# Re-dividing the layer-2 PSUM banks between the Scalar and Vector engines, with the closing schedule moved to match

A Trainium2 kernel in raw Bass, reviewed for correctness before it was run.

## The reference

~~~python
import numpy as np
import jax
import jax.numpy as jnp
def _softmax(x, axis=-1):
    return jax.nn.softmax(x, axis=axis)
def _gelu(x):
    return jax.nn.gelu(x, approximate=True)
def _silu(x):
    return jax.nn.silu(x)
def _sigmoid(x):
    return jax.nn.sigmoid(x)
def _layernorm(x, axis=-1, eps=1e-05):
    m = jnp.mean(x, axis=axis, keepdims=True)
    v = jnp.var(x, axis=axis, keepdims=True)
    return (x - m) / jnp.sqrt(v + eps)
def _scatter_add(tgt, idx, src, axis=0):
    return tgt.at[idx].add(src)
def _segment_sum(src, seg, n):
    return jax.ops.segment_sum(src, seg, n)
kernel_name = 'mk_dlrm_tower_d1_rec_r8_13831d'
def setup_inputs(seed: int=0):
    np.random.seed(seed)
    _w = jnp.asarray
    def _rec_inputs():
        import jax
        import jax.numpy as jnp
        _tk = jax.random.key(seed)
        dense_ctx = jax.random.normal(jax.random.fold_in(_tk, 190), (512, 16), jnp.float32)
        ids = jnp.stack([jax.random.randint(jax.random.fold_in(_tk, 200 + f), (512,), 0, v, jnp.int32) for f, v in enumerate([125000, 12500, 12500, 1000, 1250, 1000, 1000, 1250, 125000, 1250, 1000, 1250, 12500, 1000, 1250, 12500, 1250, 1250, 125000, 1250, 125000, 1250, 125000, 12500, 12500, 125000, 1000, 1250, 125000, 1250, 12500, 125000, 1250, 125000, 1250, 125000, 125000, 125000, 1250])], axis=1)
        tbl_0 = 0.05 * jax.random.normal(jax.random.fold_in(_tk, 500 + 0), (125000, 16), jnp.float32)
        tbl_1 = 0.05 * jax.random.normal(jax.random.fold_in(_tk, 500 + 1), (12500, 16), jnp.float32)
        tbl_2 = 0.05 * jax.random.normal(jax.random.fold_in(_tk, 500 + 2), (12500, 16), jnp.float32)
        tbl_3 = 0.05 * jax.random.normal(jax.random.fold_in(_tk, 500 + 3), (1000, 16), jnp.float32)
        tbl_4 = 0.05 * jax.random.normal(jax.random.fold_in(_tk, 500 + 4), (1250, 16), jnp.float32)
        tbl_5 = 0.05 * jax.random.normal(jax.random.fold_in(_tk, 500 + 5), (1000, 16), jnp.float32)
        tbl_6 = 0.05 * jax.random.normal(jax.random.fold_in(_tk, 500 + 6), (1000, 16), jnp.float32)
        tbl_7 = 0.05 * jax.random.normal(jax.random.fold_in(_tk, 500 + 7), (1250, 16), jnp.float32)
        tbl_8 = 0.05 * jax.random.normal(jax.random.fold_in(_tk, 500 + 8), (125000, 16), jnp.float32)
        tbl_9 = 0.05 * jax.random.normal(jax.random.fold_in(_tk, 500 + 9), (1250, 16), jnp.float32)
        tbl_10 = 0.05 * jax.random.normal(jax.random.fold_in(_tk, 500 + 10), (1000, 16), jnp.float32)
        tbl_11 = 0.05 * jax.random.normal(jax.random.fold_in(_tk, 500 + 11), (1250, 16), jnp.float32)
        tbl_12 = 0.05 * jax.random.normal(jax.random.fold_in(_tk, 500 + 12), (12500, 16), jnp.float32)
        tbl_13 = 0.05 * jax.random.normal(jax.random.fold_in(_tk, 500 + 13), (1000, 16), jnp.float32)
        tbl_14 = 0.05 * jax.random.normal(jax.random.fold_in(_tk, 500 + 14), (1250, 16), jnp.float32)
        tbl_15 = 0.05 * jax.random.normal(jax.random.fold_in(_tk, 500 + 15), (12500, 16), jnp.float32)
        tbl_16 = 0.05 * jax.random.normal(jax.random.fold_in(_tk, 500 + 16), (1250, 16), jnp.float32)
        tbl_17 = 0.05 * jax.random.normal(jax.random.fold_in(_tk, 500 + 17), (1250, 16), jnp.float32)
        tbl_18 = 0.05 * jax.random.normal(jax.random.fold_in(_tk, 500 + 18), (125000, 16), jnp.float32)
        tbl_19 = 0.05 * jax.random.normal(jax.random.fold_in(_tk, 500 + 19), (1250, 16), jnp.float32)
        tbl_20 = 0.05 * jax.random.normal(jax.random.fold_in(_tk, 500 + 20), (125000, 16), jnp.float32)
        tbl_21 = 0.05 * jax.random.normal(jax.random.fold_in(_tk, 500 + 21), (1250, 16), jnp.float32)
        tbl_22 = 0.05 * jax.random.normal(jax.random.fold_in(_tk, 500 + 22), (125000, 16), jnp.float32)
        tbl_23 = 0.05 * jax.random.normal(jax.random.fold_in(_tk, 500 + 23), (12500, 16), jnp.float32)
        tbl_24 = 0.05 * jax.random.normal(jax.random.fold_in(_tk, 500 + 24), (12500, 16), jnp.float32)
        tbl_25 = 0.05 * jax.random.normal(jax.random.fold_in(_tk, 500 + 25), (125000, 16), jnp.float32)
        tbl_26 = 0.05 * jax.random.normal(jax.random.fold_in(_tk, 500 + 26), (1000, 16), jnp.float32)
        tbl_27 = 0.05 * jax.random.normal(jax.random.fold_in(_tk, 500 + 27), (1250, 16), jnp.float32)
        tbl_28 = 0.05 * jax.random.normal(jax.random.fold_in(_tk, 500 + 28), (125000, 16), jnp.float32)
        tbl_29 = 0.05 * jax.random.normal(jax.random.fold_in(_tk, 500 + 29), (1250, 16), jnp.float32)
        tbl_30 = 0.05 * jax.random.normal(jax.random.fold_in(_tk, 500 + 30), (12500, 16), jnp.float32)
        tbl_31 = 0.05 * jax.random.normal(jax.random.fold_in(_tk, 500 + 31), (125000, 16), jnp.float32)
        tbl_32 = 0.05 * jax.random.normal(jax.random.fold_in(_tk, 500 + 32), (1250, 16), jnp.float32)
        tbl_33 = 0.05 * jax.random.normal(jax.random.fold_in(_tk, 500 + 33), (125000, 16), jnp.float32)
        tbl_34 = 0.05 * jax.random.normal(jax.random.fold_in(_tk, 500 + 34), (1250, 16), jnp.float32)
        tbl_35 = 0.05 * jax.random.normal(jax.random.fold_in(_tk, 500 + 35), (125000, 16), jnp.float32)
        tbl_36 = 0.05 * jax.random.normal(jax.random.fold_in(_tk, 500 + 36), (125000, 16), jnp.float32)
        tbl_37 = 0.05 * jax.random.normal(jax.random.fold_in(_tk, 500 + 37), (125000, 16), jnp.float32)
        tbl_38 = 0.05 * jax.random.normal(jax.random.fold_in(_tk, 500 + 38), (1250, 16), jnp.float32)
        _rk = jax.random.fold_in(_tk, 7)
        W_top1 = 0.05 * jax.random.normal(jax.random.fold_in(_tk, 801), (400, 512), jnp.float32)
        W_top2 = 0.0441942 * jax.random.normal(jax.random.fold_in(_tk, 802), (512, 256), jnp.float32)
        W_top3 = 0.0625 * jax.random.normal(jax.random.fold_in(_tk, 803), (256, 1), jnp.float32)
        b_top1 = jnp.zeros((512,), jnp.float32)
        b_top2 = jnp.zeros((256,), jnp.float32)
        return (dense_ctx, ids, tbl_0, tbl_1, tbl_2, tbl_3, tbl_4, tbl_5, tbl_6, tbl_7, tbl_8, tbl_9, tbl_10, tbl_11, tbl_12, tbl_13, tbl_14, tbl_15, tbl_16, tbl_17, tbl_18, tbl_19, tbl_20, tbl_21, tbl_22, tbl_23, tbl_24, tbl_25, tbl_26, tbl_27, tbl_28, tbl_29, tbl_30, tbl_31, tbl_32, tbl_33, tbl_34, tbl_35, tbl_36, tbl_37, tbl_38, W_top1, b_top1, W_top2, b_top2, W_top3)
    dense_ctx, ids, tbl_0, tbl_1, tbl_2, tbl_3, tbl_4, tbl_5, tbl_6, tbl_7, tbl_8, tbl_9, tbl_10, tbl_11, tbl_12, tbl_13, tbl_14, tbl_15, tbl_16, tbl_17, tbl_18, tbl_19, tbl_20, tbl_21, tbl_22, tbl_23, tbl_24, tbl_25, tbl_26, tbl_27, tbl_28, tbl_29, tbl_30, tbl_31, tbl_32, tbl_33, tbl_34, tbl_35, tbl_36, tbl_37, tbl_38, W_top1, b_top1, W_top2, b_top2, W_top3 = _rec_inputs()
    def _L0_rec_setup():
        import jax, jax.numpy as jnp
        import numpy as np
        B, F0, D = (256, 39, 16)
        CROSS = [128, 128, 128]
        key = jax.random.key(seed)
        k0, k1, k2, k3 = jax.random.split(key, 4)
        inputs = jax.random.normal(k0, (B, F0, D), dtype=jnp.float32)
        f0 = jax.random.normal(k1, (F0 * F0, CROSS[0]), dtype=jnp.float32) * 0.05
        f1 = jax.random.normal(k2, (CROSS[0] * F0, CROSS[1]), dtype=jnp.float32) * 0.05
        f2 = jax.random.normal(k3, (CROSS[1] * F0, CROSS[2]), dtype=jnp.float32) * 0.05
        return {'inputs': inputs, 'f0': f0, 'f1': f1, 'f2': f2}
    _L0_rec_all = _L0_rec_setup()
    _L0_rec_in = {k: v for k, v in _L0_rec_all.items() if k in ('f0', 'f1', 'f2')}
    del _L0_rec_all
    return {'dense_ctx': dense_ctx, 'ids': ids, 'tbl_0': tbl_0, 'tbl_1': tbl_1, 'tbl_2': tbl_2, 'tbl_3': tbl_3, 'tbl_4': tbl_4, 'tbl_5': tbl_5, 'tbl_6': tbl_6, 'tbl_7': tbl_7, 'tbl_8': tbl_8, 'tbl_9': tbl_9, 'tbl_10': tbl_10, 'tbl_11': tbl_11, 'tbl_12': tbl_12, 'tbl_13': tbl_13, 'tbl_14': tbl_14, 'tbl_15': tbl_15, 'tbl_16': tbl_16, 'tbl_17': tbl_17, 'tbl_18': tbl_18, 'tbl_19': tbl_19, 'tbl_20': tbl_20, 'tbl_21': tbl_21, 'tbl_22': tbl_22, 'tbl_23': tbl_23, 'tbl_24': tbl_24, 'tbl_25': tbl_25, 'tbl_26': tbl_26, 'tbl_27': tbl_27, 'tbl_28': tbl_28, 'tbl_29': tbl_29, 'tbl_30': tbl_30, 'tbl_31': tbl_31, 'tbl_32': tbl_32, 'tbl_33': tbl_33, 'tbl_34': tbl_34, 'tbl_35': tbl_35, 'tbl_36': tbl_36, 'tbl_37': tbl_37, 'tbl_38': tbl_38, 'W_top1': W_top1, 'b_top1': b_top1, 'W_top2': W_top2, 'b_top2': b_top2, 'W_top3': W_top3, 'L0_rec_f0': _L0_rec_in['f0'], 'L0_rec_f1': _L0_rec_in['f1'], 'L0_rec_f2': _L0_rec_in['f2']}
def reference(dense_ctx, ids, tbl_0, tbl_1, tbl_2, tbl_3, tbl_4, tbl_5, tbl_6, tbl_7, tbl_8, tbl_9, tbl_10, tbl_11, tbl_12, tbl_13, tbl_14, tbl_15, tbl_16, tbl_17, tbl_18, tbl_19, tbl_20, tbl_21, tbl_22, tbl_23, tbl_24, tbl_25, tbl_26, tbl_27, tbl_28, tbl_29, tbl_30, tbl_31, tbl_32, tbl_33, tbl_34, tbl_35, tbl_36, tbl_37, tbl_38, W_top1, b_top1, W_top2, b_top2, W_top3, L0_rec_f0, L0_rec_f1, L0_rec_f2):
    import jax
    import jax.numpy as jnp
    def _L0_rec_ref(inputs, f0, f1, f2):
        import jax, jax.numpy as jnp
        import numpy as np
        B, F0, D = (256, 39, 16)
        CROSS = [128, 128, 128]
        filters = [f0, f1, f2]
        x0 = inputs
        xk = inputs
        outs = []
        for W in filters:
            b, f, d = x0.shape
            g = xk.shape[1]
            z = jnp.einsum('bfd,bgd->bfgd', x0, xk).reshape(b, f * g, d)
            cur = jnp.einsum('bpd,pm->bmd', z, W)
            outs.append(cur)
            xk = cur
        result = jnp.concatenate(outs, axis=1)
        return jnp.sum(result, axis=-1)
    e = jnp.stack([tbl_0[ids[:, 0]], tbl_1[ids[:, 1]], tbl_2[ids[:, 2]], tbl_3[ids[:, 3]], tbl_4[ids[:, 4]], tbl_5[ids[:, 5]], tbl_6[ids[:, 6]], tbl_7[ids[:, 7]], tbl_8[ids[:, 8]], tbl_9[ids[:, 9]], tbl_10[ids[:, 10]], tbl_11[ids[:, 11]], tbl_12[ids[:, 12]], tbl_13[ids[:, 13]], tbl_14[ids[:, 14]], tbl_15[ids[:, 15]], tbl_16[ids[:, 16]], tbl_17[ids[:, 17]], tbl_18[ids[:, 18]], tbl_19[ids[:, 19]], tbl_20[ids[:, 20]], tbl_21[ids[:, 21]], tbl_22[ids[:, 22]], tbl_23[ids[:, 23]], tbl_24[ids[:, 24]], tbl_25[ids[:, 25]], tbl_26[ids[:, 26]], tbl_27[ids[:, 27]], tbl_28[ids[:, 28]], tbl_29[ids[:, 29]], tbl_30[ids[:, 30]], tbl_31[ids[:, 31]], tbl_32[ids[:, 32]], tbl_33[ids[:, 33]], tbl_34[ids[:, 34]], tbl_35[ids[:, 35]], tbl_36[ids[:, 36]], tbl_37[ids[:, 37]], tbl_38[ids[:, 38]]], axis=1)
    z = _L0_rec_ref(e, L0_rec_f0, L0_rec_f1, L0_rec_f2)
    z = z.reshape(z.shape[0], -1)
    h = jnp.concatenate([z, dense_ctx], axis=1)
    h = jnp.maximum(h @ W_top1 + b_top1, 0.0)
    h = jnp.maximum(h @ W_top2 + b_top2, 0.0)
    y = h @ W_top3
    return y
_drawn_inputs = setup_inputs
def setup_inputs(seed=0):
    import zlib
    import numpy as np
    out = dict(_drawn_inputs(seed))
    spreads = {'b_top1': (0.0, 0.606), 'b_top2': (0.0, 0.277)}
    factors = {'tbl_0': 4.509,
     'tbl_1': 5.386,
     'tbl_2': 4.883,
     'tbl_3': 4.85,
     'tbl_4': 4.601,
     'tbl_5': 5.189,
     'tbl_6': 4.726,
     'tbl_7': 5.001,
     'tbl_8': 4.654,
     'tbl_9': 4.774,
     'tbl_10': 4.887,
     'tbl_11': 4.596,
     'tbl_12': 4.591,
     'tbl_13': 4.516,
     'tbl_14': 4.54,
     'tbl_15': 4.704,
     'tbl_16': 5.168,
     'tbl_17': 4.831,
     'tbl_18': 5.114,
     'tbl_19': 5.088,
     'tbl_20': 4.816,
     'tbl_21': 4.712,
     'tbl_22': 4.611,
     'tbl_23': 4.922,
     'tbl_24': 4.428,
     'tbl_25': 4.716,
     'tbl_26': 4.528,
     'tbl_27': 5.025,
     'tbl_28': 4.306,
     'tbl_29': 4.847,
     'tbl_30': 5.014,
     'tbl_31': 4.45,
     'tbl_32': 5.172,
     'tbl_33': 4.855,
     'tbl_34': 4.718,
     'tbl_35': 4.548,
     'tbl_36': 4.839,
     'tbl_37': 5.321,
     'tbl_38': 4.76,
     'L0_rec_f1': 5.068,
     'L0_rec_f2': 8.0}
    for name, (base, spread) in spreads.items():
        noise = np.random.default_rng([zlib.crc32(name.encode()), seed]).standard_normal(out[name].shape)
        drawn = base * np.exp(spread * noise) if base else spread * noise
        out[name] = jnp.asarray(drawn.astype(out[name].dtype))
    for name, factor in factors.items():
        out[name] = (out[name] * factor).astype(out[name].dtype)
    return out
~~~

## The kernel before

This version passed the check below.

~~~python
from contextlib import ExitStack
import concourse.bass as bass
from concourse import mybir
F32 = mybir.dt.float32
F32R = mybir.dt.float32r
I32 = mybir.dt.int32
ALU = mybir.AluOpType
ACT = mybir.ActivationFunctionType
AX = mybir.AxisListType
P = 128
F = 39
D = 16
B = 512
M = 128
TB = P // D
NT = B // TB
GT = 4
NG = NT // GT
BT = B // P
SHIFTS = (F + 1) // 2
EXT = F + SHIFTS - 1
JC = 3
KC = JC * F
NC1 = -(-SHIFTS // JC)
KLAST = SHIFTS * F - (NC1 - 1) * KC
BANK = 512
FB = BANK // M
NB = -(-F // FB)
RING = 4
ACT_BANKS = (1, 3, 5, 7, 8)
POOL_SUMS = 3
DVE_BANKS = tuple(b for b in range(NB) if b not in ACT_BANKS)
NA = len(ACT_BANKS)
DVE_ADDS = NA - POOL_SUMS + 1
FG = F + 1
L1_AHEAD = 2
DEPTH = L1_AHEAD * GT + 1
H1, H2 = 512, 256
NDENSE = 16
BATCH = NT // BT
GATHERS = 3
CHUNK_AT = {(0, 7): 0, (1, 1): 1, (1, 6): 2, (2, 1): 3, (2, 6): 4, (3, 1): 5, (3, 6): 6, (3, 9): 7}
PAIRS_EARLY = (None, 1, 3, 5)
PAIRS_LATE = (0, 2, 4, 6)
GRAM_AFTER = 9
COPY_CUR1 = 2
CLOSE_AFTER = ((0, 1), (2,), (3,), (4,), ())
def fields(b):
    return range(b * FB, min(F, (b + 1) * FB))
DVE_PER_TILE = sum(len(fields(b)) for b in DVE_BANKS)
def dve_products_through(b):
    return sum(len(fields(x)) for x in DVE_BANKS if x <= b)
def cin_tower(nc, ids, tables, w0a, w0b, f1, f2, dense_t, w_top1, b_top1, w_top2, b_top2, w_top3,
              consts, scratch, y):
    with ExitStack() as ctx:
        def sb(name, shape, dt=F32):
            return ctx.enter_context(nc.sbuf_tensor(name, shape, dt))
        def ps(name, shape):
            return ctx.enter_context(nc.psum_tensor(name, shape, F32))
        def sem(name):
            return ctx.enter_context(nc.semaphore(name))
        idx = sb("idx", [P, BT, F], I32)
        one = sb("one", [P, 1])
        idx_batch = sb("idx_batch", [P, F], I32)
        looked = sb("looked", [P, F, D])
        ext = sb("ext", [P, D, EXT])
        const_sb = sb("const_sb", [P, P + TB])
        identity = const_sb[:, 0:P]
        same_sample = const_sb[:, P:P + TB]
        ws = sb("ws", [KC, NC1, M])
        w1_hi = sb("w1_hi", [P, F * M], F32R)
        w1_lo = sb("w1_lo", [P, F * M], F32R)
        w2 = sb("w2", [P, F, M])
        wt3 = sb("wt3", [P, H2 // P])
        bt1 = sb("bt1", [P, H1 // P])
        bt2 = sb("bt2", [P, H2 // P])
        e_pairs = sb("e_pairs", [P, GT, EXT])
        e_tile = sb("e_tile", [P, GT, EXT])
        pair_prod = sb("pair_prod", [P, 2, GT, KC])
        z = sb("z", [KC, 2, GT * P])
        cur1 = sb("cur1", [P, GT * P])
        cur1_hi = sb("cur1_hi", [P, GT, P], F32R)
        cur1_lo = sb("cur1_lo", [P, GT, P], F32R)
        act_prod = sb("act_prod", [P, NA, BANK])
        act_sum = sb("act_sum", [P, BANK])
        pool_sum = sb("pool_sum", [P, 2, BANK])
        dve_acc = sb("dve_acc", [P, 2, FB, M])
        dve_fold = sb("dve_fold", [P, FB // 2, M])
        cur2 = sb("cur2", [P, 2, M])
        e_block = sb("e_block", [P, 2, FG, TB])
        gram = sb("gram", [P, FG, B])
        w1_raw = gram[:, 0:-(-F * M // B), :].rearrange("p a b -> p (a b)")[:, 0:F * M]
        z1 = sb("z1", [P, B])
        ws_b = gram[0:KC, 32:34, :].rearrange("p a b -> p (a b)")[:, 0:NC1 * M]
        wt1 = sb("wt1", [P, 3, H1])
        wt1_dense = sb("wt1_dense", [NDENSE, H1])
        wt2 = sb("wt2", [P, H1 // P, H2])
        dense = sb("dense", [NDENSE, B])
        h1 = act_prod[:, 0:H1 // P, :]
        h2 = dve_acc[:, :, :, :].rearrange("p c j m -> p c (j m)")
        z3 = act_sum
        y_sb = pool_sum[0:1, 0, :]
        l2 = [ps(f"l2_{r}", [P, BANK]) for r in range(RING)]
        xp = [ps(f"xp_{r}", [P, BANK]) for r in range(2)]
        l1 = ps("l1", [P, BANK])
        gm = ps("gm", [P, BANK])
        ids_in = sem("ids_in")
        consts_in = sem("consts_in")
        w0_in = sem("w0_in")
        w1_in = sem("w1_in")
        w2_in = sem("w2_in")
        top_in = sem("top_in")
        one_made = sem("one_made")
        idx_copied = sem("idx_copied")
        gathered = sem("gathered")
        ext_main = sem("ext_main")
        ext_made = sem("ext_made")
        scratch_written = sem("scratch_written")
        e_pairs_in = sem("e_pairs_in")
        e_tile_in = [sem(f"e_tile_in_{q}") for q in range(GT)]
        ws_made = sem("ws_made")
        w1_hi_made = sem("w1_hi_made")
        w1_lo_made = sem("w1_lo_made")
        block_ones = sem("block_ones")
        pairs_made = sem("pairs_made")
        transposed = sem("transposed")
        z_copied = sem("z_copied")
        layer1_chunks = sem("layer1_chunks")
        cur1_copied = sem("cur1_copied")
        z1_made = sem("z1_made")
        hi_made = sem("hi_made")
        lo_made = sem("lo_made")
        layer2_bank = sem("layer2_bank")
        act_products = sem("act_products")
        dve_products = sem("dve_products")
        pool_adds = sem("pool_adds")
        dve_adds = sem("dve_adds")
        dve_folds = sem("dve_folds")
        cur2_made = sem("cur2_made")
        block_made = sem("block_made")
        gram_done = sem("gram_done")
        gram_copied = sem("gram_copied")
        z3_done = sem("z3_done")
        z3_copied = sem("z3_copied")
        top1_done = sem("top1_done")
        h1_made = sem("h1_made")
        top2_done = sem("top2_done")
        h2_made = sem("h2_made")
        top3_done = sem("top3_done")
        y_copied = sem("y_copied")
        y_out = sem("y_out")
        block = ctx.enter_context(nc.Block())
        def wait(eng, s, value):
            if not (isinstance(value, int) and value <= 0):
                eng.wait_ge(s, value)
        def groups(eng, body):
            first, last = 1, NG - 3
            for i in range(first):
                body(i, lambda n: n < NT)
            with eng.Fori(first, last) as i:
                body(i, lambda n: True)
            for i in range(last, NG):
                body(i, lambda n: n < NT)
        def slots_before(group, c):
            return group * NC1 + (c - 1 if c >= 2 else -1 if c == 1 else 0)
        def chunk_shifts(c):
            return min(JC, SHIFTS - c * JC)
        def wait_then(eng, s, value):
            eng.wait_ge(ids_in, 16)
            wait(eng, s, value)
        def batches(eng, body):
            for m in range(BATCH):
                body(m, m, 0)
            with eng.Fori(1, BT - 1) as t:
                for s in range(BATCH):
                    body(t * BATCH + s, s, t)
            for m in range((BT - 1) * BATCH, NT + DEPTH):
                body(m, m % BATCH, BT - 1)
        scratch_rows = scratch.rearrange("b (d f) -> (b d) f", f=EXT)
        @block.sync
        def _(sp):
            sp.dma_start(idx[:, :, :], ids.rearrange("(t p) f -> p t f", p=P)).then_inc(ids_in, 16)
            sp.dma_start(w1_raw.rearrange("g (f h) -> g f h", h=M),
                         f1.rearrange("(f g) h -> g f h", g=M)).then_inc(w1_in, 16)
            sp.dma_start(w2[:, :, :], f2.rearrange("(f h) m -> h f m", h=M)).then_inc(w2_in, 16)
            def write_batch(t):
                wait_then(sp, ext_made, t + 1)
                sp.dma_start(scratch[bass.ds(t * P, P), :],
                             ext[:, :, :].rearrange("p d f -> p (d f)")).then_inc(scratch_written, 16)
            group_rows = scratch_rows.rearrange("(g t p) f -> g p t f", t=GT, p=P)
            def load_pairs(group):
                sp.dma_start(e_pairs[:, :, :], group_rows[bass.ds(group, 1), :, :, :]
                             .rearrange("a p t f -> (a p) t f")).then_inc(e_pairs_in, 16)
            def load_tile(n, q):
                sp.dma_start(e_tile[:, q, :], scratch_rows[bass.ds(n * P, P), :]).then_inc(e_tile_in[q], 16)
            def loads(m, s, batch):
                n = m - DEPTH
                if not isinstance(m, int) or 0 <= n < NT - GT:
                    wait_then(sp, cur2_made, n + 1)
                    load_tile(n + GT, (s - DEPTH) % GT)
                if s % GT == GT - 1 and (not isinstance(m, int) or m < NT - GT):
                    if s == BATCH - 1:
                        write_batch(batch + 1)
                        sp.wait_ge(scratch_written, 16 * (batch + 2))
                    group = batch * (BATCH // GT) + s // GT + 1
                    wait_then(sp, pairs_made, group * NC1)
                    load_pairs(group)
            write_batch(0)
            sp.wait_ge(scratch_written, 16)
            load_pairs(0)
            for n in range(GT):
                load_tile(n, n)
            batches(sp, loads)
            sp.wait_ge(y_copied, 1)
            sp.dma_start(y.rearrange("b o -> o b"), y_sb).then_inc(y_out, 16)
            sp.wait_ge(y_out, 16)
        @block.gpsimd
        def _(pool):
            pool.wait_ge(ids_in, 16)
            def take_indices(t):
                wait_then(pool, ext_made, t)
                nc.gpsimd.tensor_copy(idx_batch[:, :], idx[:, bass.ds(t, 1), :]
                                      .rearrange("p a f -> p (a f)")).then_inc(idx_copied, 1)
                pool.wait_ge(idx_copied, t + 1)
            def gather(f):
                nc.gpsimd.indirect_dma_start(
                    out=looked[:, f, :], out_offset=None, in_=tables[f],
                    in_offset=bass.IndirectOffsetOnAxis(ap=idx_batch[:, f:f + 1], axis=0),
                ).then_inc(gathered, 16)
            def extend(t):
                pool.wait_ge(gathered, (t + 1) * 16 * F)
                wait(pool, scratch_written, t * 16)
                for made, cols, n in ((ext_main, slice(0, F), F), (ext_made, slice(F, EXT), EXT - F)):
                    if made is ext_made:
                        pool.wait_ge(ext_main, t + 1)
                    nc.gpsimd.tensor_tensor(ext[:, :, cols], looked[:, 0:n, :].rearrange("p f d -> p d f"),
                                            one[:, :].unsqueeze(2).to_broadcast([P, D, n]),
                                            ALU.mult).then_inc(made, 1)
            def make_pairs(group, c):
                if c == 0:
                    pool.wait_ge(e_pairs_in, 16 * (group + 1))
                wait(pool, transposed, slots_before(group, c))
                kc = chunk_shifts(c)
                e = e_pairs[:, :, :]
                row = list(e.ap[0])
                nc.gpsimd.tensor_tensor(
                    pair_prod[:, c % 2, :, 0:kc * F].rearrange("p t (k f) -> p t k f", f=F),
                    bass.AP(e.tensor, e.offset, [row, [EXT, GT], [0, kc], [1, F]]),
                    bass.AP(e.tensor, e.offset + c * JC, [row, [EXT, GT], [1, kc], [1, F]]),
                    ALU.mult).then_inc(pairs_made, 1)
            def make_block(n, par, q, uses):
                pool.wait_ge(e_tile_in[q], 16 * uses)
                wait(pool, gram_done, n - 1)
                if isinstance(n, int) and n < 2:
                    pool.wait_ge(block_ones, 2)
                nc.gpsimd.tensor_tensor(
                    e_block[:, par, 0:F, :],
                    e_tile[:, q, 0:F].unsqueeze(2).to_broadcast([P, F, TB]),
                    same_sample.unsqueeze(1).to_broadcast([P, F, TB]),
                    ALU.mult).then_inc(block_made, 1)
            def sum_act(n, par, a):
                adds = POOL_SUMS - 1
                pool.wait_ge(act_products, n * NA + a + 2)
                wait(pool, pool_adds, n * adds + a)
                if a == adds - 1:
                    wait(pool, dve_adds, (n - 1) * DVE_ADDS)
                nc.gpsimd.tensor_tensor(pool_sum[:, par, :] if a == adds - 1 else act_sum[:, :],
                                        act_sum[:, :] if a else act_prod[:, 0, :],
                                        act_prod[:, a + 1, :], ALU.add).then_inc(pool_adds, 1)
            take_indices(0)
            nc.gpsimd.memset(one[:, :], 1.0).then_inc(one_made, 1)
            for f in range(F):
                gather(f)
            pool.wait_ge(one_made, 1)
            extend(0)
            def body(m, s, batch):
                n = m - DEPTH
                real = not isinstance(m, int)
                more = real or batch < BT - 1
                if more and s == 0:
                    take_indices(batch + 1)
                gathers = list(range(s * GATHERS, min(F, (s + 1) * GATHERS))) if more else []
                if more and s == BATCH - 2:
                    extend(batch + 1)
                if real or n >= 0:
                    uses = batch * (BATCH // GT) + (s - DEPTH) // GT + 1
                    if not real and m >= NT:
                        uses += BATCH // GT
                    par, q = (s - DEPTH) % 2, (s - DEPTH) % GT
                    make_block(n, par, q, uses)
                if gathers:
                    gather(gathers.pop(0))
                group = batch * (BATCH // GT) + s // GT
                if (real or m < NT) and PAIRS_EARLY[s % GT] is not None:
                    make_pairs(group, PAIRS_EARLY[s % GT])
                if real or n >= 0:
                    for a in range(POOL_SUMS - 1):
                        sum_act(n, par, a)
                        if gathers:
                            gather(gathers.pop(0))
                for f in gathers:
                    gather(f)
                if real or m < NT:
                    make_pairs(group, PAIRS_LATE[s % GT])
            batches(pool, body)
        @block.scalar
        def _(act):
            act.dma_start(const_sb[:, :], consts).then_inc(consts_in, 16)
            act.dma_start(ws[:, :, :], w0a).then_inc(w0_in, 16)
            act.dma_start(ws_b, w0b.rearrange("p c m -> p (c m)")).then_inc(w0_in, 16)
            act.dma_start(wt1[:, :, :], w_top1[0:3 * M, :].rearrange("(c p) n -> p c n", p=P)).then_inc(top_in, 16)
            act.dma_start(wt1_dense[:, :], w_top1[3 * M:, :]).then_inc(top_in, 16)
            act.dma_start(wt2[:, :, :], w_top2.rearrange("(c p) n -> p c n", p=P)).then_inc(top_in, 16)
            act.dma_start(dense[:, :], dense_t).then_inc(top_in, 16)
            act.dma_start(wt3[:, :], w_top3).then_inc(top_in, 16)
            act.dma_start(bt1[:, :], b_top1).then_inc(top_in, 16)
            act.dma_start(bt2[:, :], b_top2).then_inc(top_in, 16)
            act.wait_ge(w1_in, 16)
            nc.scalar.copy(w1_hi[:, :], w1_raw).then_inc(w1_hi_made, 1)
            def copy_z(group, c):
                wait(act, layer1_chunks, slots_before(group, c))
                act.wait_ge(transposed, group * NC1 + c + 1)
                k = chunk_shifts(c) * F
                nc.scalar.copy(z[0:k, c % 2, :], xp[c % 2][0:k, :]).then_inc(z_copied, 1)
            def copy_cur1(group):
                act.wait_ge(layer1_chunks, (group + 1) * NC1)
                wait(act, lo_made, GT * group)
                wait(act, z1_made, group)
                nc.scalar.copy(cur1[:, :], l1[:, :]).then_inc(cur1_copied, 1)
            for c in range(NC1):
                copy_z(0, c)
            copy_cur1(0)
            def copy_gram(n):
                act.wait_ge(gram_done, n + 1)
                if isinstance(n, int) and n == 0:
                    act.wait_ge(w1_lo_made, 1)
                nc.scalar.copy(gram[:, :, bass.ds(n * TB, TB)],
                               gm[:, 0:FG * TB].rearrange("p (f b) -> p f b", b=TB)).then_inc(gram_copied, 1)
            def body(i, there):
                for q in range(GT):
                    n = i * GT + q
                    act.wait_ge(e_tile_in[q], 16 * (i + 1))
                    first = isinstance(n, int) and n == 0
                    second_group = list(range(NC1)) if first else []
                    for r, b in enumerate(ACT_BANKS):
                        while second_group and second_group[0] < b:
                            copy_z(1, second_group.pop(0))
                        act.wait_ge(layer2_bank, n * NB + b + 1)
                        if r < POOL_SUMS:
                            wait(act, pool_adds, (n - 1) * (POOL_SUMS - 1) + max(r, 1))
                        else:
                            wait(act, dve_adds, (n - 1) * DVE_ADDS + r - POOL_SUMS + 1)
                        for j, f in enumerate(fields(b)):
                            last = nc.scalar.activation(act_prod[:, r, j * M:(j + 1) * M],
                                                        l2[(q * NB + b) % RING][:, j * M:(j + 1) * M],
                                                        ACT.Copy, scale=e_tile[:, q, f:f + 1])
                        last.then_inc(act_products, 1)
                        if r == (NA - 1 if first else COPY_CUR1) and q == 0 and there(n + GT):
                            copy_cur1(i + 1)
                        for at, c in CHUNK_AT.items():
                            if (c < NC1 and at[0] == q and (r == 0 or at[1] > ACT_BANKS[r - 1])
                                    and at[1] <= b and there(n + L1_AHEAD * GT)):
                                copy_z(i + L1_AHEAD, c)
                    if not (isinstance(n, int) and n == 0):
                        copy_gram(n - 1)
            groups(act, body)
            copy_gram(NT - 1)
            act.wait_ge(z3_done, 1)
            nc.scalar.copy(z3[:, :], gm[:, :]).then_inc(z3_copied, 1)
            for c in range(H1 // P):
                act.wait_ge(top1_done, c + 1)
                nc.scalar.activation(h1[:, c, :], l2[c][:, :], ACT.Relu, bias=bt1[:, c:c + 1]).then_inc(h1_made, 1)
            for c in range(H2 // P):
                act.wait_ge(top2_done, c + 1)
                nc.scalar.activation(h2[:, c, :], xp[c][:, :], ACT.Relu, bias=bt2[:, c:c + 1]).then_inc(h2_made, 1)
            act.wait_ge(top3_done, 1)
            nc.scalar.copy(y_sb, l1[0:1, :]).then_inc(y_copied, 1)
        @block.vector
        def _(dve):
            dve.wait_ge(w0_in, 32)
            nc.vector.tensor_tensor(ws[:, :, :].rearrange("p c m -> p (c m)"),
                                    ws[:, :, :].rearrange("p c m -> p (c m)"), ws_b,
                                    ALU.add).then_inc(ws_made, 1)
            dve.wait_ge(consts_in, 16)
            for par in range(2):
                nc.vector.tensor_copy(e_block[:, par, F, :], same_sample).then_inc(block_ones, 1)
            dve.wait_ge(w1_hi_made, 1)
            nc.vector.tensor_tensor(w1_lo[:, :], w1_raw, w1_hi[:, :].bitcast(F32),
                                    ALU.subtract).then_inc(w1_lo_made, 1)
            def split_hi(n, q, group):
                dve.wait_ge(cur1_copied, group + 1)
                wait(dve, layer2_bank, (n - GT + 1) * NB)
                nc.vector.tensor_copy(cur1_hi[:, q, :], cur1[:, q * P:(q + 1) * P]).then_inc(hi_made, 1)
            def split_lo(n, q):
                dve.wait_ge(hi_made, n + 1)
                nc.vector.tensor_tensor(cur1_lo[:, q, :], cur1[:, q * P:(q + 1) * P],
                                        cur1_hi[:, q, :].bitcast(F32), ALU.subtract).then_inc(lo_made, 1)
            def sum_cur1(group):
                nc.vector.tensor_reduce(z1[:, bass.ts(group, GT * TB)],
                                        cur1[:, :].rearrange("p (b d) -> p b d", d=D),
                                        AX.X, ALU.add).then_inc(z1_made, 1)
            for n in range(GT - 1):
                split_hi(n, n, 0)
                split_lo(n, n)
            sum_cur1(0)
            def add_banks(n, par, r, share):
                if r == 0:
                    dve.wait_ge(dve_products, (n + 1) * DVE_PER_TILE)
                else:
                    dve.wait_ge(dve_adds, n * DVE_ADDS + r)
                acc = dve_acc[:, par, :, :].rearrange("p j m -> p (j m)")
                nc.vector.tensor_tensor(acc, acc, share, ALU.add).then_inc(dve_adds, 1)
            def close(n, par, step):
                if step < NA - POOL_SUMS:
                    dve.wait_ge(act_products, n * NA + POOL_SUMS + step + 1)
                    add_banks(n, par, step, act_prod[:, POOL_SUMS + step, :])
                elif step == DVE_ADDS - 1:
                    dve.wait_ge(pool_adds, (n + 1) * (POOL_SUMS - 1))
                    add_banks(n, par, step, pool_sum[:, par, :])
                elif step == DVE_ADDS:
                    dve.wait_ge(dve_adds, (n + 1) * DVE_ADDS)
                    nc.vector.tensor_tensor(dve_fold[:, :, :], dve_acc[:, par, 0:FB // 2, :],
                                            dve_acc[:, par, FB // 2:FB, :], ALU.add).then_inc(dve_folds, 1)
                elif step == DVE_ADDS + 1:
                    dve.wait_ge(dve_folds, n + 1)
                    wait(dve, gram_done, n - 1)
                    nc.vector.tensor_tensor(cur2[:, par, :], dve_fold[:, 0, :], dve_fold[:, 1, :],
                                            ALU.add).then_inc(cur2_made, 1)
            def body(i, there):
                for q in range(GT):
                    n = i * GT + q
                    par = q % 2
                    dve.wait_ge(e_tile_in[q], 16 * (i + 1))
                    done = 0
                    for r, b in enumerate(DVE_BANKS):
                        dve.wait_ge(layer2_bank, n * NB + b + 1)
                        for j, f in enumerate(fields(b)):
                            acc = dve_acc[:, par, j, :]
                            part = l2[(q * NB + b) % RING][:, j * M:(j + 1) * M]
                            if r == 0:
                                nc.vector.tensor_scalar(acc, part, e_tile[:, q, f:f + 1], None,
                                                        ALU.mult).then_inc(dve_products, 1)
                            else:
                                dve.wait_ge(dve_products, n * DVE_PER_TILE + done - FB + 1)
                                nc.vector.scalar_tensor_tensor(acc, part, e_tile[:, q, f:f + 1], acc,
                                                               ALU.mult, ALU.add).then_inc(dve_products, 1)
                            done += 1
                        if not (isinstance(n, int) and n == 0):
                            for step in CLOSE_AFTER[r]:
                                close(n - 1, 1 - par, step)
                        if r == 1 and there(n + GT - 1):
                            split_hi(n + GT - 1, (q + GT - 1) % GT, i + (q + GT - 1) // GT)
                        if r == 2 and there(n + GT - 1):
                            split_lo(n + GT - 1, (q + GT - 1) % GT)
                        if r == 4 and q == 1 and there(n + GT):
                            sum_cur1(i + 1)
            groups(dve, body)
            for step in range(DVE_ADDS + 2):
                close(NT - 1, 1, step)
        @block.tensor
        def _(pe):
            def transpose(group, c):
                pe.wait_ge(pairs_made, group * NC1 + c + 1)
                wait(pe, z_copied, slots_before(group, c))
                k = chunk_shifts(c) * F
                for t in range(GT):
                    last = nc.tensor.transpose(xp[c % 2][0:k, t * P:(t + 1) * P],
                                               pair_prod[:, c % 2, t, 0:k], identity)
                last.then_inc(transposed, 1)
            def layer1(group, c):
                if c == 0:
                    wait(pe, cur1_copied, group)
                pe.wait_ge(z_copied, group * NC1 + c + 1)
                k = chunk_shifts(c) * F
                nc.tensor.matmul(l1[:, :], ws[0:k, c, :], z[0:k, c % 2, :], start=(c == 0),
                                 stop=(c == NC1 - 1)).then_inc(layer1_chunks, 1)
            def chunk_step(group, c):
                if c < NC1:
                    transpose(group, c)
                if c > 0:
                    layer1(group, c - 1)
            def gram_tile(n, par):
                pe.wait_ge(cur2_made, n + 1)
                pe.wait_ge(block_made, n + 1)
                wait(pe, gram_copied, n)
                nc.tensor.matmul(gm[:, 0:FG * TB], cur2[:, par, :],
                                 e_block[:, par, :, :].rearrange("p f b -> p (f b)"),
                                 start=True, stop=True).then_inc(gram_done, 1)
            def bank_is_free(n, b):
                dn, b = (0, b - RING) if b >= RING else (-1, b - RING + NB)
                if b in ACT_BANKS:
                    wait(pe, act_products, (n + dn) * NA + ACT_BANKS.index(b) + 1)
                else:
                    wait(pe, dve_products, (n + dn) * DVE_PER_TILE + dve_products_through(b))
            pe.wait_ge(consts_in, 16)
            pe.wait_ge(ws_made, 1)
            for c in range(NC1 + 1):
                chunk_step(0, c)
            pe.wait_ge(w1_lo_made, 1)
            def body(i, there):
                for q in range(GT):
                    n = i * GT + q
                    pe.wait_ge(lo_made, n + 1)
                    for b in range(NB):
                        bank = l2[(q * NB + b) % RING]
                        bank_is_free(n, b)
                        cols = slice(b * BANK, b * BANK + len(fields(b)) * M)
                        out = bank[:, 0:len(fields(b)) * M]
                        nc.tensor.matmul(out, cur1_hi[:, q, :], w1_lo[:, cols], start=True, stop=False)
                        nc.tensor.matmul(out, cur1_lo[:, q, :], w1_hi[:, cols], start=False, stop=False)
                        nc.tensor.matmul(out, cur1_hi[:, q, :], w1_hi[:, cols], start=False,
                                         stop=True).then_inc(layer2_bank, 1)
                        if b == GRAM_AFTER and not (isinstance(n, int) and n == 0):
                            gram_tile(n - 1, 1 - q % 2)
                        if isinstance(n, int) and n == 0 and b <= NC1:
                            chunk_step(1, b)
                        if (q, b) in CHUNK_AT and there(n + L1_AHEAD * GT):
                            chunk_step(i + L1_AHEAD, CHUNK_AT[q, b])
            groups(pe, body)
            gram_tile(NT - 1, 1)
            pe.wait_ge(w2_in, 16)
            pe.wait_ge(gram_copied, NT)
            for f in range(F):
                last = nc.tensor.matmul(gm[:, :], w2[:, f, :], gram[:, f, :], start=(f == 0), stop=(f == F - 1))
            last.then_inc(z3_done, 1)
            pe.wait_ge(top_in, 16 * 7)
            pe.wait_ge(z1_made, NG)
            for c in range(H1 // P):
                bank_is_free(NT, c)
                cols = slice(c * P, (c + 1) * P)
                nc.tensor.matmul(l2[c][:, :], wt1[:, 0, cols], z1[:, :], start=True, stop=False)
                nc.tensor.matmul(l2[c][:, :], wt1[:, 1, cols], gram[:, F, :], start=False, stop=False)
                nc.tensor.matmul(l2[c][:, :], wt1_dense[:, cols], dense[:, :], start=False, stop=False)
                if c == 0:
                    pe.wait_ge(z3_copied, 1)
                nc.tensor.matmul(l2[c][:, :], wt1[:, 2, cols], z3[:, :], start=False,
                                 stop=True).then_inc(top1_done, 1)
            for c in range(H2 // P):
                for k in range(H1 // P):
                    pe.wait_ge(h1_made, k + 1)
                    last = nc.tensor.matmul(xp[c][:, :], wt2[:, k, c * P:(c + 1) * P], h1[:, k, :],
                                            start=(k == 0), stop=(k == H1 // P - 1))
                last.then_inc(top2_done, 1)
            for c in range(H2 // P):
                pe.wait_ge(h2_made, c + 1)
                last = nc.tensor.matmul(l1[0:1, :], wt3[:, c:c + 1], h2[:, c, :], start=(c == 0),
                                        stop=(c == H2 // P - 1))
            last.then_inc(top3_done, 1)
def kernel(**inputs):
    import numpy as np
    import concourse.bacc as bacc
    from concourse.bass_utils import run_bass_kernel_spmd
    nc = bacc.Bacc("TRN2", target_bir_lowering=False, num_devices=1)
    arrays = {}
    def given(name, a):
        a = np.ascontiguousarray(a)
        arrays[name] = a
        return nc.dram_tensor(name, a.shape, mybir.dt.from_np(a.dtype), kind="ExternalInput").ap()
    f0 = np.asarray(inputs["L0_rec_f0"])
    c, j, f = np.meshgrid(np.arange(NC1), np.arange(JC), np.arange(F), indexing="ij")
    k = JC * c + j
    other = (f + k) % F
    padded = np.concatenate([f0, np.zeros((1, M), f0.dtype)])
    one = np.where(k < SHIFTS, f * F + other, F * F).reshape(NC1, KC).T
    two = np.where((k < SHIFTS) & (k > 0), other * F + f, F * F).reshape(NC1, KC).T
    consts = np.concatenate([np.eye(P, dtype=np.float32),
                             np.repeat(np.eye(TB, dtype=np.float32), D, axis=0)], axis=1)
    args = dict(
        ids=given("ids", inputs["ids"]),
        tables=[given(f"tbl_{t}", inputs[f"tbl_{t}"]) for t in range(F)],
        w0a=given("w0a", padded[one]),
        w0b=given("w0b", padded[two]),
        f1=given("f1", inputs["L0_rec_f1"]),
        f2=given("f2", inputs["L0_rec_f2"]),
        dense_t=given("dense_t", np.asarray(inputs["dense_ctx"]).T),
        w_top1=given("w_top1", inputs["W_top1"]),
        b_top1=given("b_top1", np.asarray(inputs["b_top1"]).reshape(H1 // P, P).T),
        w_top2=given("w_top2", inputs["W_top2"]),
        b_top2=given("b_top2", np.asarray(inputs["b_top2"]).reshape(H2 // P, P).T),
        w_top3=given("w_top3", np.asarray(inputs["W_top3"]).reshape(H2 // P, P).T),
        consts=given("consts", consts),
        scratch=nc.dram_tensor("scratch", (B, D * EXT), F32, kind="Internal").ap(),
        y=nc.dram_tensor("y", (B, 1), F32, kind="ExternalOutput").ap(),
    )
    cin_tower(nc, **args)
    r = run_bass_kernel_spmd(nc, [arrays], core_ids=[0])
    return r.results[0]["y"]
~~~

## The change

The change moves layer-2 product work off the Vector engine. The Scalar engine now scales six of the ten PSUM banks per tile, and the Vector engine keeps four full banks of four fields each. `CLOSE_AFTER`, `COPY_CUR1` and the `sum_cur1` position are adjusted to the new bank counts, so the previous tile is still closed around bank 6 and `cur1` is still refreshed after bank 5.

~~~diff
--- before.py
+++ after.py
@@ -26,9 +26,9 @@
 BANK = 512
 FB = BANK // M
 NB = -(-F // FB)
 RING = 4
-ACT_BANKS = (1, 3, 5, 7, 8)
+ACT_BANKS = (0, 2, 4, 5, 7, 9)
 POOL_SUMS = 3
 DVE_BANKS = tuple(b for b in range(NB) if b not in ACT_BANKS)
 NA = len(ACT_BANKS)
 DVE_ADDS = NA - POOL_SUMS + 1
@@ -42,10 +42,10 @@
 CHUNK_AT = {(0, 7): 0, (1, 1): 1, (1, 6): 2, (2, 1): 3, (2, 6): 4, (3, 1): 5, (3, 6): 6, (3, 9): 7}
 PAIRS_EARLY = (None, 1, 3, 5)
 PAIRS_LATE = (0, 2, 4, 6)
 GRAM_AFTER = 9
-COPY_CUR1 = 2
-CLOSE_AFTER = ((0, 1), (2,), (3,), (4,), ())
+COPY_CUR1 = 3
+CLOSE_AFTER = ((0,1), (2,), (3,4,5), ())
 def fields(b):
     return range(b * FB, min(F, (b + 1) * FB))
 DVE_PER_TILE = sum(len(fields(b)) for b in DVE_BANKS)
 def dve_products_through(b):
@@ -451,9 +451,9 @@
                         if r == 1 and there(n + GT - 1):
                             split_hi(n + GT - 1, (q + GT - 1) % GT, i + (q + GT - 1) // GT)
                         if r == 2 and there(n + GT - 1):
                             split_lo(n + GT - 1, (q + GT - 1) % GT)
-                        if r == 4 and q == 1 and there(n + GT):
+                        if r == 3 and q == 1 and there(n + GT):
                             sum_cur1(i + 1)
             groups(dve, body)
             for step in range(DVE_ADDS + 2):
                 close(NT - 1, 1, step)
~~~

## The check

The check is the build for the chip, then a run in the instruction-level simulator with its race detector on. The run must end, and the outputs must be finite and agree with the reference within bounds. The ways it can end:

A. it passes
B. a data race: two accesses to the same memory (SBUF, PSUM or DRAM) that nothing orders, a PSUM bank conflict among them
C. a semaphore race: a wait that different increments can meet, or an increment or clear that is not ordered with a wait and can change what the wait sees
D. deadlock or hang: instructions wait on each other for ever, whether the build finds the cycle, the simulator stops, or the run times out
E. NaN or inf turns up in an output or on the way
F. wrong values: finite, but they differ from the reference by more than the check allows
G. a read of memory that was never written or still holds another tile's data, or an access out of bounds
H. the build refuses the kernel: no space, an operand or instruction that the hardware rules do not allow, or a check of the builder such as low-precision accumulation
I. the chip stops the program with an error

## The review, before the run

**Constants.** `NB` is 10. Banks 0 to 8 hold four fields and bank 9 holds three (36 to 38). `NA` goes from 5 to 6, `DVE_BANKS` becomes (1, 3, 6, 8), `DVE_PER_TILE` goes from 19 to 16 and `DVE_ADDS` from 3 to 4.

**Least trusted place: bank 9 in `act_prod`.**
- Bank 9 used to belong to the Vector engine, which touches only real fields through `dve_acc[:, par, j, :]` for `j, f in enumerate(fields(b))`.
- It is now ACT index `r = 5`. The writer is `nc.scalar.activation(act_prod[:, r, j * M:(j + 1) * M], ...)` for j = 0, 1, 2, so only columns 0 to 383 of slot 5 are written.
- The reader is `close` step 2: `add_banks(n, par, step, act_prod[:, POOL_SUMS + step, :])`. That is slot 5 at its full 512 columns, added to all of `dve_acc`.
- Nothing writes columns 384 to 511 of slot 5. There is no memset, and the alias `h1 = act_prod[:, 0:H1 // P, :]` covers slots 0 to 3 only, at the end.
- The simulator holds NaN there. At the close of tile 0, `dve_acc[:, 0, 3, :]` becomes NaN. `dve_fold[:, 1, :]` is field 1 plus field 3, so it becomes NaN. `cur2` is the sum of the two folds, so all of it is NaN. It then passes through `gram` and `z3` to `y`.
- The old ACT set (1, 3, 5, 7, 8) had four fields in every bank, so the full-width read was valid there.

**Ring of l2 banks.** `bank_is_free` takes its index from `ACT_BANKS.index(b)` or `dve_products_through(b)`, both derived from the new sets. For tile 0 and b < 4 the thresholds are -4, -1, 0 and 0, all skipped. The final use, `bank_is_free(NT, c)`, covers banks 6 to 9 of tile 63. Safe.

**Vector counts.** All four DVE banks have four fields. The wait `n * DVE_PER_TILE + done - FB + 1` therefore names the same field of the previous DVE bank. Steps 0 to 2 add ACT slots, step 3 adds the pool sum, step 4 folds and step 5 makes `cur2`. `CLOSE_AFTER` has four entries covering 0 to 5, and the tail loop runs `range(DVE_ADDS + 2)`, which is six steps. Safe.

**Reuse of `act_prod`.** Slots 3, 4 and 5 wait for `(n - 1) * DVE_ADDS` plus 1, 2, 3, the three adds that read them. Slots 0 to 2 wait on `pool_adds` as before. Ordered.

**Reload of `e_tile`.** `load_tile` waits for `cur2_made`. That follows `act_products` reaching `n * 6 + 6`, so the bank 9 activations are covered.

**`cur1` hand-over.**
- ACT blocks in `copy_cur1(i + 1)` after bank 5, on `lo_made >= 4(i + 1)`.
- That increment comes from DVE tile 4i after bank 6. PE can fill bank 6 because ACT has already drained bank 2.
- The closes ahead of `split_lo` need only tile 4i-1's sums and older gram work. No cycle.
- `sum_cur1` at `r == 3` runs every group and follows the `cur1_copied` wait in `split_hi`.

**First tile.** `second_group` copies chunks 0 and 1 before bank 2, 2 and 3 before bank 4, 4 before bank 5, and 5 and 6 before bank 7. Each PE `layer1(1, b - 1)` finds its `z_copied` count (8 through 14) in time. `copy_cur1(1)` sits at `r == 5`, after bank 9; PE reaches that bank using ACT bank 5. No deadlock.

**`CHUNK_AT` on ACT.** Positions 1, 6 and 7 fall on ACT banks 2, 7 and 7, each once. The entry at 9 is chunk 7, excluded by `c < NC1`.

**Space.** `act_prod` grows by 2 KiB. Summing the declared SBUF tensors gives about 212.4 kB per partition. The Trainium skill ("SBUF — State Buffer") gives about 208 KiB usable, which is 212,992 bytes. It should fit with a few hundred bytes spare, so a small refusal risk remains.

**Kind of failure.** The cause is a read of unwritten memory. Since such memory is filled with NaN, the symptom should be a non-finite value, first in `dve_acc` and then in `y`.

Chances: A 2%, B 3%, C 1%, D 3%, E 58%, F 2%, G 25%, H 5%, I 1%.

Forecast: E.

## The result

The version read memory that it had not written, or went out of bounds.

~~~text
RuntimeError: Attempt to read data for sbuf tensor act_prod (id: 26) accessed memory that's partially uninitialized
~~~

## The repair

A later version passed the same check. Against the failing version:

~~~diff
--- before.py
+++ after.py
@@ -27,8 +27,8 @@
 FB = BANK // M
 NB = -(-F // FB)
 RING = 4
-ACT_BANKS = (0, 2, 4, 5, 7, 9)
-POOL_SUMS = 3
+ACT_BANKS = (1, 2, 4, 5, 7, 8)
+POOL_SUMS = 4
 DVE_BANKS = tuple(b for b in range(NB) if b not in ACT_BANKS)
 NA = len(ACT_BANKS)
 DVE_ADDS = NA - POOL_SUMS + 1
@@ -43,8 +43,8 @@
 PAIRS_EARLY = (None, 1, 3, 5)
 PAIRS_LATE = (0, 2, 4, 6)
 GRAM_AFTER = 9
-COPY_CUR1 = 3
-CLOSE_AFTER = ((0,1), (2,), (3,4,5), ())
+COPY_CUR1 = 4
+CLOSE_AFTER = ((0,1), (2,), (3,4), ())
 def fields(b):
     return range(b * FB, min(F, (b + 1) * FB))
 DVE_PER_TILE = sum(len(fields(b)) for b in DVE_BANKS)
~~~

## Which parts matter

Each of these was run through the same check:

- only the part of the repair at lines 30 to 31 (from `ACT_BANKS = (0, 2, 4, 5, 7, 9)`) of the failing version: passed the check
- only the part of the repair at lines 46 to 47 (from `COPY_CUR1 = 3`) of the failing version: read memory that it had not written, or went out of bounds, as before

## Why

**The fault.** `F` is 39 and `FB` is 4, so `fields(b)` returns four fields for banks 0 to 8 and three (36, 37, 38) for bank 9. The change set `ACT_BANKS = (0, 2, 4, 5, 7, 9)`, which gives bank 9 to the Scalar engine as index r = 5.

The writer of that slot is the loop `for j, f in enumerate(fields(b))`, with target `act_prod[:, r, j * M:(j + 1) * M]`. With r = 5 it runs for j = 0, 1, 2 and fills columns 0 to 383. The slot is `BANK` = 512 columns wide, and no memset or other instruction writes columns 384 to 511. The alias `h1` covers slots 0 to 3 only.

The reader takes the whole slot. With `NA` = 6 and `POOL_SUMS` = 3, `close` step 2 meets `step < NA - POOL_SUMS` and passes `act_prod[:, POOL_SUMS + step, :]`, which is slot 5, to `add_banks`. `CLOSE_AFTER` lists step 2 at r = 1, and tile 0 closes nothing, so the first such read is in tile 1, after the Vector engine's second bank, closing tile 0.

That read has 384 written columns and 128 unwritten ones. This fits "accessed memory that's partially uninitialized" for `act_prod`. All waits are met: the read is correctly ordered after the activations, but a quarter of what it reads was never produced.

The earlier set (1, 3, 5, 7, 8) had four fields in every bank, so the full-width read was sound. Bank 9 was then on the Vector engine, whose bank loop works field by field into `dve_acc[:, par, j, :]`. Its first bank, with four fields, had already filled all of `dve_acc[:, par]`.

**The repair.** `ACT_BANKS = (1, 2, 4, 5, 7, 8)` again contains only four-field banks, so all six slots are written in full before anyone reads them. `DVE_BANKS` becomes (0, 3, 6, 9). Bank 0 fills the accumulator and bank 9 adds into three of its four field columns. This is a cure: no reader of `act_prod` touches unwritten bytes.

`POOL_SUMS = 4` moves slot 3 to the Pool engine's sum. By itself it would not help. With the failing bank set, slot 5 would still be read at full width, now by step 1 (not run).

The runs of parts agree. Lines 30 to 31 alone passed. Lines 46 to 47 alone (`COPY_CUR1`, `CLOSE_AFTER`) failed as before. Those two lines have nothing to do with this fault. In the part that passed, the leftover step 5 in `((0,1), (2,), (3,4,5), ())` matches no branch of `close`, because `DVE_ADDS` is then 3 and the last live step is 4.

**Not settled.** The two lines of the passing part were not run apart. Changing `ACT_BANKS` alone should be enough (not run). The message gives neither the instruction nor the columns; that slot 5 is the one rests on the code, where it is the only slot left partly unwritten.

## On a chip

It would do harm on a chip: nothing in the code stops the read, so each tile's close would add whatever bytes lie in columns 384 to 511 of slot 5 into `dve_acc`, and from there into `cur2` and `y`, unless those bytes happened to be zero. This rests on the code; nothing shown says what SBUF holds there when the kernel starts.

## The review in hindsight

The review found the cause but chose another letter. It placed the fault at bank 9, named writer and reader, and wrote that "Nothing writes columns 384 to 511 of slot 5." It even stated "The cause is a read of unwritten memory," and then forecast E at 58% against G at 25%.

The step that went wrong is "the symptom should be a non-finite value, first in `dve_acc` and then in `y`". It assumed that the read would go through and the NaN would travel. The code order puts the read first: step 2's `tensor_tensor` must read slot 5 before any NaN can be written to `dve_acc`. A checker that objects to the read stops there, and case G names that event. The kernel's code does not say whether the check objects at the read; the message shows that it does.

The runs shown contradict none of its other closed suspicions, but they do not test them all: the failing version stopped at the read, and the versions that passed use another bank set. The space doubt is settled too: the repaired version has the same six slots in `act_prod` and passed.

## What to carry to other kernels

When work units move between engines, look for the short last unit and compare what its new writer fills with what its new reader takes. A loop over real fields and a full-width read cover the same bytes while every unit is full; a short unit leaves a tail that the reader takes and that loop does not write. If some bytes are read that nothing wrote, the read is the first event, ahead of any NaN that it could spread; here the check stopped at the read itself.
